# Shorter sorted lists in the first step, key projection moved to the wide PSUM buffers, and input loads split into two groups

A Trainium2 kernel in raw Bass, reviewed for correctness before it was run.

## The reference

~~~python
import numpy as np
import jax
import jax.numpy as jnp
def _softmax(x, axis=-1):
    return jax.nn.softmax(x, axis=axis)
def _gelu(x):
    return jax.nn.gelu(x, approximate=True)
def _silu(x):
    return jax.nn.silu(x)
def _sigmoid(x):
    return jax.nn.sigmoid(x)
def _layernorm(x, axis=-1, eps=1e-05):
    m = jnp.mean(x, axis=axis, keepdims=True)
    v = jnp.var(x, axis=axis, keepdims=True)
    return (x - m) / jnp.sqrt(v + eps)
def _scatter_add(tgt, idx, src, axis=0):
    return tgt.at[idx].add(src)
def _segment_sum(src, seg, n):
    return jax.ops.segment_sum(src, seg, n)
kernel_name = 'mk_adj_resnorm_d1_adj_r2_8183cb'
def setup_inputs(seed: int=0):
    np.random.seed(seed)
    _w = jnp.asarray
    def _rec_inputs():
        import jax
        import jax.numpy as jnp
        _gk = jax.random.key(seed)
        x = -0.0005207 + 1.001 * jax.random.normal(jax.random.fold_in(_gk, 1), (4096, 128), jnp.float32)
        _w = (1.0 + jnp.arange(4096, dtype=jnp.float32)) ** (-0.5)
        _w = _w / _w.mean()
        _pij = jnp.clip(0.000976562 * _w[:, None] * _w[None, :], 0.0, 1.0)
        _a = jax.random.uniform(jax.random.fold_in(_gk, 2), (4096, 4096)) < _pij
        _a = jnp.logical_or(_a, jnp.eye(4096, dtype=bool))
        _af = _a.astype(jnp.float32)
        _af = _af * jax.random.uniform(jax.random.fold_in(_gk, 3), (4096, 4096), jnp.float32, 0.05, 1)
        adj = _af
        return (x, adj)
    x, adj = _rec_inputs()
    def _L0_gnn_setup():
        import jax, jax.numpy as jnp
        import numpy as np
        D_IN = 128
        D_ATTN = 64
        STEPS = 2
        TOP_P = 0.9
        TAU = 1.0
        LN_EPS = 1e-05
        N_NODES = 4096
        def _top_p_attention(X, W1, W2, W3):
            q = X @ W1.T @ W2.T
            k = X @ W3.T
            logits = q @ k.T / TAU
            probs = jax.nn.softmax(logits, axis=-1)
            idx = jnp.argsort(-probs, axis=-1)
            sp = jnp.take_along_axis(probs, idx, axis=-1)
            cs = jnp.cumsum(sp, axis=-1)
            keep_sorted = cs - sp < TOP_P
            rows = jnp.arange(probs.shape[0])[:, None]
            mask = jnp.zeros(probs.shape, dtype=bool).at[rows, idx].set(keep_sorted)
            A = probs * mask
            return A / jnp.maximum(A.sum(-1, keepdims=True), 1e-12)
        key = jax.random.key(seed)
        ks = jax.random.split(key, 8)
        N, d, da, steps = (N_NODES, D_IN, D_ATTN, STEPS)
        X = jax.random.normal(ks[0], (N, d), dtype=jnp.float32)
        S = jax.random.uniform(ks[1], (N, N), dtype=jnp.float32)
        W1 = jax.random.normal(ks[2], (da, d), dtype=jnp.float32) / np.sqrt(d)
        W2 = jax.random.normal(ks[3], (da, da), dtype=jnp.float32) / np.sqrt(da)
        W3 = jax.random.normal(ks[4], (da, d), dtype=jnp.float32) / np.sqrt(d)
        U1 = jax.random.normal(ks[5], (steps, d, d), dtype=jnp.float32) / np.sqrt(d)
        U2 = jax.random.normal(ks[6], (steps, d, d), dtype=jnp.float32) / np.sqrt(d)
        ln_g = jnp.ones((d,), dtype=jnp.float32)
        ln_b = jnp.zeros((d,), dtype=jnp.float32)
        return {'X': X, 'S': S, 'W1': W1, 'W2': W2, 'W3': W3, 'U1': U1, 'U2': U2, 'ln_g': ln_g, 'ln_b': ln_b}
    _L0_gnn_all = _L0_gnn_setup()
    _L0_gnn_in = {k: v for k, v in _L0_gnn_all.items() if k in ('W1', 'W2', 'W3', 'U1', 'U2', 'ln_g', 'ln_b')}
    del _L0_gnn_all
    return {'x': x, 'adj': adj, 'L0_gnn_W1': _L0_gnn_in['W1'], 'L0_gnn_W2': _L0_gnn_in['W2'], 'L0_gnn_W3': _L0_gnn_in['W3'], 'L0_gnn_U1': _L0_gnn_in['U1'], 'L0_gnn_U2': _L0_gnn_in['U2'], 'L0_gnn_ln_g': _L0_gnn_in['ln_g'], 'L0_gnn_ln_b': _L0_gnn_in['ln_b']}
def reference(x, adj, L0_gnn_W1, L0_gnn_W2, L0_gnn_W3, L0_gnn_U1, L0_gnn_U2, L0_gnn_ln_g, L0_gnn_ln_b):
    import jax
    import jax.numpy as jnp
    def _L0_gnn_ref(X, S, W1, W2, W3, U1, U2, ln_g, ln_b):
        import jax, jax.numpy as jnp
        import numpy as np
        D_IN = 128
        D_ATTN = 64
        STEPS = 2
        TOP_P = 0.9
        TAU = 1.0
        LN_EPS = 1e-05
        N_NODES = 4096
        def _top_p_attention(X, W1, W2, W3):
            q = X @ W1.T @ W2.T
            k = X @ W3.T
            logits = q @ k.T / TAU
            probs = jax.nn.softmax(logits, axis=-1)
            idx = jnp.argsort(-probs, axis=-1)
            sp = jnp.take_along_axis(probs, idx, axis=-1)
            cs = jnp.cumsum(sp, axis=-1)
            keep_sorted = cs - sp < TOP_P
            rows = jnp.arange(probs.shape[0])[:, None]
            mask = jnp.zeros(probs.shape, dtype=bool).at[rows, idx].set(keep_sorted)
            A = probs * mask
            return A / jnp.maximum(A.sum(-1, keepdims=True), 1e-12)
        N = X.shape[0]
        R = S + jnp.eye(N, dtype=X.dtype)
        R = R / R.sum(-1, keepdims=True)
        Z = jnp.zeros_like(X)
        Xf = X
        Xa = X
        for n in range(STEPS):
            A = _top_p_attention(Xa, W1, W2, W3)
            Xf = R @ Xf
            Xa = A @ Xa
            Z = Z + Xf @ U1[n].T + Xa @ U2[n].T
        h = X + Z
        mu = h.mean(-1, keepdims=True)
        var = jnp.mean((h - mu) ** 2, axis=-1, keepdims=True)
        return (h - mu) / jnp.sqrt(var + LN_EPS) * ln_g + ln_b
    x = _layernorm(x + _L0_gnn_ref(x, adj, L0_gnn_W1, L0_gnn_W2, L0_gnn_W3, L0_gnn_U1, L0_gnn_U2, L0_gnn_ln_g, L0_gnn_ln_b), axis=-1)
    return x
_drawn_inputs = setup_inputs
def setup_inputs(seed=0):
    import zlib
    import numpy as np
    out = dict(_drawn_inputs(seed))
    spreads = {'L0_gnn_ln_g': (1.0, 0.2), 'L0_gnn_ln_b': (0.0, 0.1)}
    factors = {}
    for name, (base, spread) in spreads.items():
        noise = np.random.default_rng([zlib.crc32(name.encode()), seed]).standard_normal(out[name].shape)
        drawn = base * np.exp(spread * noise) if base else spread * noise
        out[name] = jnp.asarray(drawn.astype(out[name].dtype))
    for name, factor in factors.items():
        out[name] = (out[name] * factor).astype(out[name].dtype)
    return out
~~~

## The kernel before

This version passed the check below.

Parts that the change does not touch are left out, as marked.

~~~python
import math
from contextlib import ExitStack
import concourse.bass as bass
from concourse import mybir
FP32 = mybir.dt.float32
FP32R = mybir.dt.float32r
BF16 = mybir.dt.bfloat16
INT32 = mybir.dt.int32
ALU = mybir.AluOpType
ACT = mybir.ActivationFunctionType
AX = mybir.AxisListType
def gnn_kernel(
    nc: bass.Bass,
    x: bass.AP,
    xT: bass.AP,
    adj: bass.AP,
    adjT: bass.AP,
    w1: bass.AP,
    w2T: bass.AP,
    w3T: bass.AP,
    u1T: bass.AP,
    u2T: bass.AP,
# ... lines 23 to 25 left out
):
    N, D = x.shape
    DA = w1.shape[0]
    STEPS = u1T.shape[1]
    P = 128
    T = N // P
    BI = adjT.shape[3]
    NB = N // BI
    TB = BI // P
    JT = N // P
    UNIT = 1024
    NU = N // UNIT
    UB = TB * NU
    MU = JT // 2
    CHUNK = 256
    CU = UNIT // CHUNK
    NC8 = NU * CU * 8
    TOP = 64
    ROUNDS = TOP // 8
    SORTS = 2 * ROUNDS
    NS = SORTS // (NU * CU)
    JQ = JT // 4
    assert JT == 2 * UB
    TOP_P = 0.9
    LN_EPS = 1e-5
    SPAN = 10.75
    assert (1 - TOP_P) / N > 2.0 ** -15.5
    FIRST = 10
    FINE = 23
    FLOOR = -20.0
    NONE = 1 << 20
    LOWEST = -1e30
    ctx = ExitStack()
    with ctx:
        def sb(name, shape, dt=FP32):
            return ctx.enter_context(nc.sbuf_tensor(name, shape, dt))
        def pb(name, shape, dt=FP32):
            return ctx.enter_context(nc.psum_tensor(name, shape, dt))
        def sem(name):
            return ctx.enter_context(nc.semaphore(name))
        xa_dram = nc.dram_tensor("xa_dram", [N, D], FP32, kind="Internal").ap()
        list_dram = [nc.dram_tensor(f"list_dram{s}", [N + P, 2], INT32, kind="Internal").ap() for s in range(STEPS)]
        cut_dram = [nc.dram_tensor(f"cut_dram{s}", [N, 1], FP32, kind="Internal").ap() for s in range(STEPS)]
        norm_dram = [nc.dram_tensor(f"norm_dram{s}", [P * T, 1], FP32, kind="Internal").ap() for s in range(STEPS)]
# ... lines 70 to 88 left out
        wq = sb("wq", [D, P])
        wk = sb("wk", [D, P])
        w1_sb = sb("w1_sb", [DA, D])
        w2T_sb = sb("w2T_sb", [DA, DA])
        u_sb = sb("u_sb", [D, 2, STEPS, D])
        gain = sb("gain", [P, D])
        shift = sb("shift", [P, D])
        ident = sb("ident", [P, P])
        ones = sb("ones", [P, P])
        before = sb("before", [P, P])
        ids = sb("ids", [P, T, 2], INT32)
        fresh = sb("fresh", [P, (T + 1) * 2], INT32)
        cand = sb("cand", [P, 2, NC8])
        top = sb("top", [P, TB, TOP])
        rel_prob = sb("rel_prob", [P, 2, TB, TOP])
        cum_keep = sb("cum_keep", [P, 2, TB, TOP])
        rel, prob, cum, keep = rel_prob[:, 0], rel_prob[:, 1], cum_keep[:, 0], cum_keep[:, 1]
        restart = sb("restart", [P, TB, TOP])
        c8 = sb("c8", [P, TB])
        c8r = sb("c8r", [P, TB])
        mx = sb("mx", [P, TB])
        umax = sb("umax", [P, T * NU])
        usum = sb("usum", [P, T * NU])
        ud = sb("ud", [P, UB])
        ue = sb("ue", [P, UB])
        target = sb("target", [P, TB])
        low = sb("low", [P, TB])
# ... lines 116 to 119 left out
        hard = sb("hard", [P, TB])
        tally = sb("tally", [P, 2 * TB])
        s4 = sb("s4", [P, TB])
        base = sb("base", [P, 1])
        place = sb("place", [P, T], INT32)
        ncut = sb("ncut", [P, T])
        norm = sb("norm", [P, T])
        rinv = sb("rinv", [P, T])
        count = sb("count", [P, 1], INT32)
        assert 2 * TB * TOP == BI
        cutA = rel_prob[:].rearrange("p o t k -> p (o t k)")
        cutB = cum_keep[:].rearrange("p o t k -> p (o t k)")
        cuth = sb("cuth", [DA + 2, BI], FP32R)
        sign = sb("sign", [DA + 2, 1])
        xg = sb("xg", [P, D])
        gid = sb("gid", [P, 2], INT32)
        gid_out = sb("gid_out", [P, 2], INT32)
        href = sb("href", [P, 1])
        href_out = sb("href_out", [P, 1])
        hsum = sb("hsum", [P, 2, NU])
        htotal = sb("htotal", [P, 1])
        htarget = sb("htarget", [P, 1])
# ... lines 142 to 164 left out
            return mq[rows, bass.ds(i % 2, 1), 1, :].rearrange("p o c -> p (o c)")
        rowexp = adj_in[:].rearrange("p h a b -> p h (a b)")
        rest = ebuf[:, 0:N // UNIT, :].rearrange("p a b -> p (a b)")
        psL = [pb(f"psL{b}", [P, UNIT]) for b in range(3)]
        psO = pb("psO", [P, BI])
        psT = pb("psT", [P, TB, D])
        psQ = psT[:].rearrange("p t d -> p (t d)")
        psS = psQ
        loaded = sem("loaded")
        ready = sem("ready")
        pool_c = sem("pool_c")
        met = sem("met")
        chain_p = sem("chain_p")
        w_ps, w_sb, z_sb = sem("w_ps"), sem("w_sb"), sem("z_sb")
        chain_v = sem("chain_v")
        stats_v = sem("stats_v")
        sorted_v = sem("sorted_v")
        chain_a = sem("chain_a")
        wiped = sem("wiped")
        stored = sem("stored")
        def step_sems(s):
            names = ["k_ps", "k_act", "k_dve"]
            for phase in ("r", "m"):
                names += [f"{phase}_{name}" for name in (
                    "q_ps", "q_hi", "q_lo",
                    "l_ps", "exp_done",
                    "o_sb", "n_ps", "y_sb",
# ... lines 192 to 196 left out
                      "h_flag", "h_flags", "h_mid", "h_log", "h_cut", "h_norm", "h_out", "h_done"]
            names += ["norm_in", "cut_in", "cut_used", "masked", "mixed"]
            names += ["xa_out"] if s < STEPS - 1 else ["var_sb", "normed", "res_sb"]
            names += ["adj_added", "colsum", "rows_ps", "rows_sb"] if s == 0 else []
            signals = {name: sem(f"{name}{s}") for name in names}
            signals["adj_in"] = [sem(f"adj_in{s}_{k}") for k in range(2)]
            return signals
        S = [step_sems(s) for s in range(STEPS)]
        block = ctx.enter_context(nc.Block())
        LOADS = 10
        def cols(i, w=BI):
            return bass.ds(i * w, w)
        def buffer(k, units):
            return 1 if k == units - 1 and units % 3 == 1 else k % 3
        def user_before(k, units):
            before = [b for b in range(-units, k) if buffer(b % units, units) == buffer(k, units)]
            return before[-1]
        def slot(k, units):
            return k * units // 16
        def features(s):
            return xn if s == 0 else xa
        def flows(s):
            return xn if s == 0 else xf
        @block.sync
        def _(sp):
            for dst, src in ((xn[:], x.rearrange("(t p) d -> p t d", p=P)), (xaT[:], xT), (w1_sb[:], w1),
                             (w2T_sb[:], w2T), (wk[:, 0:DA], w3T), (wk[:, DA:P], w3T), (u_sb[:, 0], u1T),
                             (u_sb[:, 1], u2T), (gain[:], ln_g), (shift[:], ln_b)):
                sp.dma_start(dst, src).then_inc(loaded, 16)
            sp.wait_ge(ready, 1)
            for s in range(STEPS):
                sp.dma_start(list_dram[s].rearrange("(p t) c -> p (t c)", p=P), fresh[:]).then_inc(wiped, 16)
            for s in range(STEPS):
                g = S[s]
                def rank_loads(i, first):
                    for r in range(4):
                        if not (first and r < 2):
                            sp.wait_ge(g["adj_used"], i * 4 + r - 1)
                            if s == 0:
                                sp.wait_ge(g["adj_added"], i * 4 + r - 1)
                        sp.dma_start(adj_in[:, r % 2], adjT[i, :, r * JQ:(r + 1) * JQ, :]).then_inc(g["adj_in"][r % 2], 16)
                rank_loads(0, True)
                with sp.Fori(1, NB) as i:
                    rank_loads(i, False)
                sp.wait_ge(g["h_done"], 1)
                sp.dma_start(norm[:], norm_dram[s].rearrange("(p t) o -> p (t o)", p=P)).then_inc(g["norm_in"], 16)
                def mix_loads(i, first):
                    if not first:
                        sp.wait_ge(g["cut_used"], i)
                    rows = cut_dram[s].rearrange("n o -> o n")[:, bass.ds(i * BI, BI)]
                    sp.dma_start(cutA[DA:DA + 1, :], rows).then_inc(g["cut_in"], 16)
                    sp.dma_start(cutA[DA + 1:DA + 2, :], rows).then_inc(g["cut_in"], 16)
                    sp.dma_start(cutB[DA + 1:DA + 2, :], rows).then_inc(g["cut_in"], 16)
                def mix_store(i):
                    if s < STEPS - 1:
                        sp.wait_ge(g["m_y_sb"], i + 1)
                        sp.dma_start(xa_dram[bass.ds(i * BI, BI), :].rearrange("(t p) d -> p t d", p=P),
                                     xa[:, bass.ds(i * TB, TB), :]).then_inc(g["xa_out"], 16)
                    else:
                        sp.wait_ge(g["res_sb"], i + 1)
                        sp.dma_start(out[bass.ds(i * BI, BI), :].rearrange("(t p) d -> p t d", p=P),
                                     t1[:]).then_inc(stored, 16)
# ... lines 259 to 264 left out
                mix_store(NB - 1)
            sp.wait_ge(stored, 16 * NB + 16)
        @block.gpsimd
        def _(pool):
# ... lines 269 to 290 left out
            for s in range(STEPS):
                g = S[s]
                source = x if s == 0 else xa_dram
                if s == 0:
                    pool.wait_ge(wiped, 16 * STEPS)
                def add_columns(i):
                    if i > 0:
# ... lines 298 to 349 left out
                with pool.Fori(0, tiles) as c:
                    pool.wait_ge(g["h_x"], c * 32 + 32)
                    pool.wait_ge(g["h_xt"], c + 1)
                    pool.wait_ge(g["h_exp"], c * NU + NU)
                    pool.sem_inc(met, 1)
                    link(nc.gpsimd.tensor_copy(gid_out[:], gid[:]))
# ... lines 356 to 370 left out
                if s == STEPS - 1:
# ... lines 372 to 377 left out
                    with pool.Fori(0, NB) as i:
                        pool.sem_clear(chain_p)
                        chain[0] = 0
                        for ln in range(2):
                            pool.wait_ge(g["var_sb"], i * 2 + ln + 1)
                            chained(nc.gpsimd.tensor_tensor(rstd[:], var[:], power[:], ALU.pow))
                            last = nc.gpsimd.tensor_tensor(t1b, t1b, rstd[:].unsqueeze(2).to_broadcast([P, TB, D]), ALU.mult)
                            if ln == 0:
                                chained(last)
                                chained(nc.gpsimd.tensor_tensor(t1b, t1b, gain[:].unsqueeze(1).to_broadcast([P, TB, D]), ALU.mult))
                                chained(nc.gpsimd.tensor_tensor(t1b, t1b, shift[:].unsqueeze(1).to_broadcast([P, TB, D]), ALU.add))
                                nc.gpsimd.tensor_tensor(t1b, t1b, xn[:, bass.ds(i * TB, TB), :], ALU.add).then_inc(g["normed"], 1)
                            else:
                                last.then_inc(g["res_sb"], 1)
        @block.tensor
        def _(pe):
            pe.wait_ge(loaded, 16 * LOADS)
            nc.tensor.matmul(psQ[:, 0:DA], w1_sb[:], w2T_sb[:], start=True, stop=True).then_inc(w_ps, 1)
            pe.wait_ge(w_sb, 1)
            pe.wait_ge(ready, 2)
            for s in range(STEPS):
                g = S[s]
                xs, fs = features(s), flows(s)
                if s > 0:
                    pe.wait_ge(S[s - 1]["m_z_add"], NB)
                nc.tensor.matmul(psQ, wk[:], xaT[:, 0:BI], start=True, stop=True).then_inc(g["k_ps"], 1)
                with pe.Fori(1, NB) as i:
                    pe.wait_ge(g["k_dve"], i)
                    nc.tensor.matmul(psQ, wk[:], xaT[:, cols(i)], start=True, stop=True).then_inc(g["k_ps"], 1)
                pe.wait_ge(g["k_dve"], NB)
                def finish_transpose(ph, i):
                    pe.wait_ge(g[f"{ph}_o_sb"], i + 1)
                    for t in range(TB):
                        last = nc.tensor.transpose(psT[:, t, :], oT[:, t * P:(t + 1) * P], ident[:])
                    last.then_inc(g[f"{ph}_n_ps"], 1)
                def finish_back(ph, i):
                    pe.wait_ge(g[f"{ph}_y_sb"], i + 1)
                    for t in range(TB):
                        last = nc.tensor.transpose(psT[:, t, :], yn[:, t, :], ident[:])
                    last.then_inc(g[f"{ph}_yt_ps"], 1)
                def finish_u(ph, i):
                    pe.wait_ge(g[f"{ph}_yt_sb"], i + 1)
                    for t in range(TB):
                        last = nc.tensor.matmul(psT[:, t, :], yT[:, t * P:(t + 1) * P],
                                                u_sb[:, 0 if ph == "r" else 1, s, :], start=True, stop=True)
                    last.then_inc(g[f"{ph}_z_ps"], 1)
                def rank_q(i):
                    nc.tensor.matmul(psQ, wq[:], xaT[:, cols(i)], start=True, stop=True).then_inc(g["r_q_ps"], 1)
                def rank_block(i, prev, more):
                    def adj_with(k):
                        few, many = (0, 1, 1, 1), 3
                        counts = few + (many,) * (UB // 2) + (2, 1, 1, 1)
                        assert len(counts) == UB and sum(counts) == JT
                        return range(sum(counts[:k]), sum(counts[:k + 1]))
                    def adj_part(j):
                        r = j // JQ
                        if j % JQ == 0:
                            pe.wait_ge(g["adj_in"][r % 2], (i * 2 + r // 2) * 16 + 16)
                        last = nc.tensor.matmul(psO[:], fs[:, j, :], adj_in[:, r % 2, j % JQ, :],
                                                start=(j == 0), stop=(j == JT - 1))
                        if j % JQ == JQ - 1:
                            last.then_inc(g["adj_used"], 1)
                    pe.wait_ge(g["r_q_lo"], i + 1)
                    for t in range(TB):
                        if t == TB - 1:
                            pe.wait_ge(g["r_q_lo2"], i + 1)
                        for u in range(NU):
                            k = t * NU + u
                            if k == UB - 2 and more:
                                if prev is not None:
                                    pe.wait_ge(g["st_tally"], prev + 1)
                                rank_q(i + 1)
                            if not (prev is None and user_before(k, UB) < 0):
                                pe.wait_ge(g["r_exp_done"], i * UB + user_before(k, UB) + 1)
                            for hb in range(2):
                                c = (u * 2 + hb) * BI
                                o = psL[buffer(k, UB)][:, hb * BI:(hb + 1) * BI]
                                nc.tensor.matmul(o, qA[:, t * P:(t + 1) * P], kA[:, c:c + BI], start=True, stop=False)
                                last = nc.tensor.matmul(o, qB[0:DA, t * P:(t + 1) * P], kB[0:DA, c:c + BI],
                                                        start=False, stop=True)
                            last.then_inc(g["r_l_ps"], 1)
                            if prev is not None:
                                if k == slot(2, UB):
# ... lines 461 to 478 left out
                def row_sums(i):
                    pe.wait_ge(g["colsum"], i + 1)
                    for t in range(TB):
                        for c in range(2):
                            last = nc.tensor.matmul(psS[:, t:t + 1], colsum[:, c, t * P:(t + 1) * P], ones[:, 0:1],
                                                    start=(c == 0), stop=(c == 1))
                    last.then_inc(g["rows_ps"], 1)
                def ranks(i):
                    pe.wait_ge(g["st_hard"], i + 1)
                    nc.tensor.matmul(psS[:, 0:TB], before[:], hard[:], start=True, stop=True)
                    nc.tensor.matmul(psS[:, TB:2 * TB], ones[:], hard[:], start=True, stop=True).then_inc(g["st_before"], 1)
                rank_q(0)
                rank_block(0, None, True)
                with pe.Fori(1, NB - 1) as i:
                    rank_block(i, i - 1, True)
                rank_block(NB - 1, NB - 2, False)
                pe.wait_ge(g["st_tally"], NB - 1)
                if s == 0:
                    row_sums(NB - 1)
                    pe.wait_ge(g["rows_sb"], NB)
                finish_transpose("r", NB - 1)
                finish_back("r", NB - 1)
# ... lines 501 to 505 left out
                def prepare(n):
                    pe.wait_ge(g["h_x"], n * 32 + 32)
                    nc.tensor.transpose(psT[:, 0, :], xg[:], ident[:]).then_inc(g["h_xt"], 1)
                    pe.wait_ge(g["h_xts"], n + 1)
                    nc.tensor.matmul(psQ[:, 0:P], wq[:], oT[:, 0:P], start=True, stop=True).then_inc(g["h_q"], 1)
                    pe.wait_ge(g["h_qlo"], n + 1)
                    for u in range(NU):
                        if u >= 3:
                            pe.wait_ge(g["h_exp"], n * NU + u - 2)
                        for hb in range(2):
                            cc = (u * 2 + hb) * BI
                            o = psL[u % 3][:, hb * BI:(hb + 1) * BI]
                            nc.tensor.matmul(o, qA[:, 0:P], kA[:, cc:cc + BI], start=True, stop=False)
                            last = nc.tensor.matmul(o, qB[0:DA, 0:P], kB[0:DA, cc:cc + BI], start=False, stop=True)
                        last.then_inc(g["h_l"], 1)
                    pe.wait_ge(g["h_exp"], n * NU + NU)
                prepare(0)
                with pe.Fori(0, tiles) as c:
                    prepare(c + 1)
                    pe.wait_ge(g["h_flag"], c + 1)
                    nc.tensor.matmul(psS[:, 0:1], ones[:], hflag[:], start=True, stop=True).then_inc(g["h_flags"], 1)
                    pe.wait_ge(g["h_mid"], c + 1)
                def mix_q(i):
                    nc.tensor.matmul(psQ, wq[:], xaT[:, cols(i)], start=True, stop=True).then_inc(g["m_q_ps"], 1)
                def mix_block(i, prev, more):
                    def logits(u):
                        if not (prev is None and user_before(u, MU) < 0):
                            pe.wait_ge(g["m_exp_done"], i * MU + user_before(u, MU) + 1)
                        for hb in range(2):
# ... lines 535 to 537 left out
                            last = nc.tensor.matmul(o, kB[:, j * P:(j + 1) * P], mqB(i, slice(0, DA + 2)),
                                                    start=False, stop=True)
                        last.then_inc(g["m_l_ps"], 1)
                    pe.wait_ge(g["m_q_lo"], i + 1)
                    for u in range(MU):
# ... lines 543 to 560 left out
                def weigh(i, u):
                    pe.wait_ge(g["masked"], i * MU + u + 1)
                    for hb in range(2):
                        j = 2 * u + hb
                        last = nc.tensor.matmul(psO[:], xs[:, j, :], ekept[:, u % 2, hb * BI:(hb + 1) * BI],
                                                start=(j == 0), stop=(j == JT - 1))
                    last.then_inc(g["mixed"], 1)
                LAG = 2
                mix_q(0)
# ... lines 570 to 577 left out
                finish_back("m", NB - 1)
                finish_u("m", NB - 1)
        @block.scalar
        def _(act):
            act.wait_ge(w_ps, 1)
            nc.scalar.copy(wq[:, 0:DA], psQ[:, 0:DA])
            nc.scalar.copy(wq[:, DA:P], psQ[:, 0:DA]).then_inc(w_sb, 1)
            for s in range(STEPS):
                g = S[s]
                with act.Fori(0, NB) as i:
                    act.wait_ge(g["k_ps"], i + 1)
                    nc.scalar.copy(kA[:, cols(i)], psQ)
                    nc.scalar.copy(kB[0:DA, cols(i)], psQ[0:DA, :]).then_inc(g["k_act"], 1)
                def q_hi(ps, sb_, i, first=0, last=TB):
                    act.wait_ge(ps, i + 1)
                    nc.scalar.copy(qA[:, first * P:last * P], psQ[:, first * P:last * P]).then_inc(sb_, 1)
                def o_copy(ph, i):
                    if ph == "r":
                        act.wait_ge(g["adj_used"], i * 4 + 4)
                    else:
                        act.wait_ge(g["mixed"], i * MU + MU)
                    nc.scalar.copy(oT[:], psO[:]).then_inc(g[f"{ph}_o_sb"], 1)
                def y_copy(ph, i):
                    act.wait_ge(g[f"{ph}_yt_ps"], i + 1)
                    src = psT[:, :, :].rearrange("p t d -> p (t d)")
                    if ph == "m" and s < STEPS - 1:
                        nc.scalar.copy(xaT[:, cols(i)], src)
                    nc.scalar.copy(yT[:], src).then_inc(g[f"{ph}_yt_sb"], 1)
                def stats_prob(i):
                    act.wait_ge(g["st_rel"], i + 1)
                    nc.scalar.activation(ue[:], ud[:], ACT.Exp)
                    nc.scalar.activation(prob[:], rel[:], ACT.Exp).then_inc(g["st_prob"], 1)
                def stats_half(i):
                    act.wait_ge(g["st_half"], i + 1)
                    nc.scalar.activation(ehalf[:], half[:], ACT.Exp).then_inc(g["st_ehalf"], 1)
                def rank_block(i, prev, more):
                    for t in range(TB):
                        for u in range(NU):
                            k = t * NU + u
                            if prev is not None and k == slot(4, UB):
                                stats_prob(prev)
                            act.wait_ge(g["umax"], i * UB + k + 1)
                            ps = psL[buffer(k, UB)]
                            nc.scalar.activation(ps[:], ps[:], ACT.Exp, bias=umax[:, bass.ds(i * UB + k, 1)],
# ... lines 622 to 633 left out
                q_hi(g["r_q_ps"], g["r_q_hi"], 0, 0, TB - 1)
                act.wait_ge(g["r_q_lo"], 1)
                q_hi(g["r_q_ps"], g["r_q_hi2"], 0, TB - 1, TB)
                rank_block(0, None, True)
# ... lines 638 to 642 left out
                stats_half(NB - 1)
                act.wait_ge(g["counted"], 1)
                tiles = act.value_load(count[0:1, 0:1], min_val=1, max_val=T)
                def prepare(n):
                    act.wait_ge(g["h_xt"], n + 1)
                    nc.scalar.copy(oT[:, 0:P], psT[:, 0, :]).then_inc(g["h_xts"], 1)
                    act.wait_ge(g["h_q"], n + 1)
                    nc.scalar.copy(qA[:, 0:P], psQ[:, 0:P]).then_inc(g["h_qhi"], 1)
                    act.wait_ge(g["h_x"], n * 32 + 32)
                    turn = n % 2
                    for u in range(NU):
                        act.wait_ge(g["h_l"], n * NU + u + 1)
                        nc.scalar.activation(rowexp[:, bass.ds(turn, 1), u * UNIT:(u + 1) * UNIT].rearrange("p o a -> p (o a)"),
                                             psL[u % 3][:], ACT.Exp, bias=href[:], scale=1.0,
                                             accum_out=hsum[:, bass.ds(turn, 1), u]).then_inc(g["h_exp"], 1)
                prepare(0)
                with act.Fori(0, tiles) as c:
                    prepare(c + 1)
                    act.wait_ge(g["h_mid"], c + 1)
                    act.wait_ge(g["h_ref"], c + 1)
                    nc.scalar.activation(hlog[:], hmid[:], ACT.Ln).then_inc(g["h_log"], 1)
                    act.wait_ge(g["h_log"], c + 1)
                    nc.scalar.activation(hcut[:], hlog[:], ACT.Identity, bias=href_out[:], scale=-1.0).then_inc(g["h_cut"], 1)
                def mix_block(i, prev, more):
                    for u in range(MU):
                        act.wait_ge(g["m_l_ps"], i * MU + u + 1)
                        if not (prev is None and u < 2):
                            act.wait_ge(g["masked"], i * MU + u - 1)
                        nc.scalar.activation(eraw[:, u % 2, :], psL[buffer(u, MU)][:], ACT.Exp).then_inc(g["m_exp_done"], 1)
                        if prev is not None and u == 1:
                            o_copy("m", prev)
# ... lines 674 to 677 left out
                def mix_q_hi(i):
                    act.wait_ge(g["m_q_ps"], i + 1)
                    nc.scalar.copy(mqA(i), psQ).then_inc(g["m_q_hi"], 1)
                mix_q_hi(0)
                mix_block(0, None, True)
# ... lines 683 to 688 left out
        def _(dve):
# ... lines 690 to 697 left out
                ins.then_inc(chain_v, 1)
                dve.wait_ge(chain_v, linked[0])
            def arrived(sem_, value):
                dve.wait_ge(sem_, value)
                dve.sem_inc(chain_v, 1)
                linked[0] += 1
            v = nc.vector
            fresh_chain()
            dve.sem_inc(stored, 16)
            dve.wait_ge(loaded, 16 * LOADS)
            dve.wait_ge(ready, 2)
            v.tensor_copy(z[:], xn[:])
            v.memset(oT[:, 0:1], 1.0)
            v.memset(restart[:], 1.0)
            v.memset(t1[:], 1.0)
            link(v.memset(base[:], 0.0))
            v.memset(restart[:, :, 0:1], 0.0)
            link(v.tensor_copy(kB[DA:DA + 2, :].rearrange("p (b c) -> p b c", c=BI),
                               t1[DA:DA + 2, :, :].rearrange("p t d -> p (t d)").unsqueeze(1).to_broadcast([2, NB, BI])))
            for s in range(STEPS):
                g = S[s]
                with dve.Fori(0, NB) as i:
                    dve.wait_ge(g["k_act"], i + 1)
                    v.tensor_tensor(kA[DA:P, cols(i)], psQ[DA:P, :], kA[DA:P, cols(i)].bitcast(FP32),
                                    ALU.subtract).then_inc(g["k_dve"], 1)
                def bc(ap, n):
                    return ap.unsqueeze(2).to_broadcast([P, TB, n])
                def q_lo(hi, lo, i, first, last):
                    dve.wait_ge(hi, i + 1)
                    c = slice(first * P, last * P)
                    v.tensor_tensor(qB[0:DA, c], psQ[0:DA, c], qA[0:DA, c].bitcast(FP32), ALU.subtract).then_inc(lo, 1)
                def z_add(ph, i):
                    dve.wait_ge(g[f"{ph}_z_ps"], i + 1)
                    zb = z[:, bass.ds(i * TB, TB), :]
                    v.tensor_tensor(zb, psT[:], zb, ALU.add).then_inc(g[f"{ph}_z_add"], 1)
                STEPS_REL, STEPS_FLOW, STEPS_CUT, STEPS_PLACE = 4, 3, 20, 10
                def stats_step(i, n):
                    if s == STEPS - 1 and n == STEPS_REL + 2:
                        return
                    if stepped[0] > 0:
# ... lines 738 to 848 left out
                def stats_with(m):
# ... lines 850 to 857 left out
                    return range(STEPS_REL + n_first + min(STEPS_PLACE, 3 * m // 2),
                                 STEPS_REL + n_first + min(STEPS_PLACE, 3 * (m + 1) // 2))
                def sort_step(t, n):
                    c = cand[:, t % 2, :]
                    if n > 0:
# ... lines 863 to 873 left out
                def rank_block(i, prev, more):
# ... lines 875 to 879 left out
                    for t in range(TB):
                        for u in range(NU):
                            k = t * NU + u
                            arrived(g["r_l_ps"], i * UB + k + 1)
                            for c in range(CU):
                                at = (u * CU + c) * 8
                                last = v.max(cand[:, t % 2, at:at + 8], psL[buffer(k, UB)][:, c * CHUNK:(c + 1) * CHUNK])
                                if c == CU - 1:
                                    linked[0] += 1
                                    last.then_inc(chain_v, 1)
                                if prev is not None or t > 0:
                                    for n in range(NS):
                                        sort_step((t - 1) % TB, (u * CU + c) * NS + n)
                                if prev is not None:
                                    for n in stats_with(k * CU + c):
                                        stats_step(prev, n)
                            dve.wait_ge(chain_v, linked[0])
                            at = u * CU * 8
                            v.tensor_reduce(umax[:, bass.ds(i * UB + k, 1)],
                                            cand[:, t % 2, at:at + CU * 8].rearrange("p (c e) -> p c e", e=8)[:, :, 0],
                                            AX.X, ALU.max, negate=True).then_inc(g["umax"], 1)
                            if u == NU - 1:
                                sort_over()
                                if t == 0 and prev is not None:
                                    for n in range(STEPS_REL):
                                        stats_step(prev, n)
                                    stats_over()
                            if prev is not None and k == UB - 3:
                                stats_over()
                                dve.sem_inc(g["st_place"], 1)
                            if k == UB - 3 and more:
                                q_lo(g["r_q_hi"], g["r_q_lo"], i + 1, 0, TB - 1)
                            if k == 1 and prev is not None and s == 0:
                                row_sums(prev)
                            if k == 0 and prev is not None:
                                q_lo(g["r_q_hi2"], g["r_q_lo2"], i, TB - 1, TB)
                q_lo(g["r_q_hi"], g["r_q_lo"], 0, 0, TB - 1)
                q_lo(g["r_q_hi2"], g["r_q_lo2"], 0, TB - 1, TB)
                rank_block(0, None, True)
                with dve.Fori(1, NB - 1) as i:
                    rank_block(i, i - 1, True)
                rank_block(NB - 1, NB - 2, False)
                for n in range(SORTS):
                    sort_step(TB - 1, n)
                sort_over()
                if s == 0:
                    row_sums(NB - 1)
# ... lines 927 to 931 left out
                dve.sem_inc(g["st_place"], 1)
                link(v.tensor_scalar(s4[:, 0:1], base[:], 0.5 * P - 0.5, 1.0 / P, ALU.add, ALU.mult))
                link(v.tensor_scalar(count[:], s4[:, 0:1], 1.0, None, ALU.max))
                link(v.memset(base[:], 0.0))
                dve.sem_inc(g["counted"], 1)
                tiles = dve.value_load(count[0:1, 0:1], min_val=1, max_val=T)
                def prepare(n):
                    dve.wait_ge(g["h_qhi"], n + 1)
                    v.tensor_tensor(qB[0:DA, 0:P], psQ[0:DA, 0:P], qA[0:DA, 0:P].bitcast(FP32), ALU.subtract).then_inc(g["h_qlo"], 1)
                few = top[:].rearrange("p t k -> p (t k)")[:, 0:NC8]
                factor = [math.exp(SPAN / 2 ** k) for k in range(FINE + 1)]
                def above(weights, out):
                    link(v.scalar_tensor_tensor(out=out, in0=weights, scalar=htry[:], in1=weights,
                                                op0=ALU.is_ge, op1=ALU.mult, accum_out=habove[:]))
                def below(weights, out):
                    link(v.scalar_tensor_tensor(out=out, in0=weights, scalar=htry[:], in1=weights,
                                                op0=ALU.is_lt, op1=ALU.mult, accum_out=hrest[:]))
                def bisect(weights, out, target, k, last):
                    above(weights, out)
                    up = factor[k] if last else factor[k + 1]
                    link(v.tensor_scalar(hstep[:], habove[:], target[:], up - up / factor[k], ALU.is_ge, ALU.mult))
                    link(v.scalar_tensor_tensor(out=htry[:], in0=hstep[:], scalar=up / factor[k], in1=htry[:],
# ... lines 954 to 1021 left out
                def attend_y(i):
# ... lines 1023 to 1026 left out
                    dve.sem_inc(g["m_y_sb"], 1)
                def center(src, dst):
                    link(v.tensor_reduce(mean[:], src, AX.X, ALU.add))
                    link(v.tensor_scalar(mean[:], mean[:], 1.0 / D, None, ALU.mult))
# ... lines 1031 to 1080 left out
BI = 512
def kernel(x, adj, L0_gnn_W1, L0_gnn_W2, L0_gnn_W3, L0_gnn_U1, L0_gnn_U2, L0_gnn_ln_g, L0_gnn_ln_b):
# ... lines 1083 to 1101 left out
    for name, a in arrays.items():
        a = np.ascontiguousarray(a)
        sent[f"in_{name}"] = a
        args.append(nc.dram_tensor(f"in_{name}", a.shape, mybir.dt.from_np(a.dtype), kind="ExternalInput").ap())
    result = nc.dram_tensor("out", (n, d), FP32, kind="ExternalOutput").ap()
# ... lines 1107 to 1110 left out
~~~

## The change

The first attention step is peaked, so 32 sorted candidates per row replace 64 there, which halves the sort work. The second step keeps 64, and rows that 32 entries do not settle go to the existing exact path. The key projection now runs through the three 1024-column `psL` buffers in four unrolled units, so the tensor, scalar and vector engines overlap where eight passes over one bank had serialised them. The weights and `xaT` load first under `loaded_first`. The waits for `xn`, `u_sb`, `gain` and `shift`, and the copy into `z`, move to where those tensors are first needed.

~~~diff
--- before.py
+++ after.py
@@ -39,12 +39,10 @@
     MU = JT // 2
     CHUNK = 256
     CU = UNIT // CHUNK
     NC8 = NU * CU * 8
-    TOP = 64
-    ROUNDS = TOP // 8
-    SORTS = 2 * ROUNDS
-    NS = SORTS // (NU * CU)
+    TOPS = [32] + [64] * (STEPS - 1)
+    MOST = max(TOPS)
     JQ = JT // 4
     assert JT == 2 * UB
     TOP_P = 0.9
     LN_EPS = 1e-5
@@ -98,13 +96,12 @@
         before = sb("before", [P, P])
         ids = sb("ids", [P, T, 2], INT32)
         fresh = sb("fresh", [P, (T + 1) * 2], INT32)
         cand = sb("cand", [P, 2, NC8])
-        top = sb("top", [P, TB, TOP])
-        rel_prob = sb("rel_prob", [P, 2, TB, TOP])
-        cum_keep = sb("cum_keep", [P, 2, TB, TOP])
-        rel, prob, cum, keep = rel_prob[:, 0], rel_prob[:, 1], cum_keep[:, 0], cum_keep[:, 1]
-        restart = sb("restart", [P, TB, TOP])
+        top_sb = sb("top", [P, TB * MOST])
+        rel_prob = sb("rel_prob", [P, 2, TB * MOST])
+        cum_keep = sb("cum_keep", [P, 2, TB * MOST])
+        restarts = [sb(f"restart{s}", [P, TB, TOPS[s]]) for s in range(STEPS)]
         c8 = sb("c8", [P, TB])
         c8r = sb("c8r", [P, TB])
         mx = sb("mx", [P, TB])
         umax = sb("umax", [P, T * NU])
@@ -125,11 +122,11 @@
         ncut = sb("ncut", [P, T])
         norm = sb("norm", [P, T])
         rinv = sb("rinv", [P, T])
         count = sb("count", [P, 1], INT32)
-        assert 2 * TB * TOP == BI
-        cutA = rel_prob[:].rearrange("p o t k -> p (o t k)")
-        cutB = cum_keep[:].rearrange("p o t k -> p (o t k)")
+        assert 2 * TB * MOST == BI
+        cutA = rel_prob[:].rearrange("p o k -> p (o k)")
+        cutB = cum_keep[:].rearrange("p o k -> p (o k)")
         cuth = sb("cuth", [DA + 2, BI], FP32R)
         sign = sb("sign", [DA + 2, 1])
         xg = sb("xg", [P, D])
         gid = sb("gid", [P, 2], INT32)
@@ -170,17 +167,17 @@
         psT = pb("psT", [P, TB, D])
         psQ = psT[:].rearrange("p t d -> p (t d)")
         psS = psQ
         loaded = sem("loaded")
+        loaded_first = sem("loaded_first")
         ready = sem("ready")
         pool_c = sem("pool_c")
         met = sem("met")
         chain_p = sem("chain_p")
-        w_ps, w_sb, z_sb = sem("w_ps"), sem("w_sb"), sem("z_sb")
+        w_ps, w_sb = sem("w_ps"), sem("w_sb")
         chain_v = sem("chain_v")
         stats_v = sem("stats_v")
         sorted_v = sem("sorted_v")
-        chain_a = sem("chain_a")
         wiped = sem("wiped")
         stored = sem("stored")
         def step_sems(s):
             names = ["k_ps", "k_act", "k_dve"]
@@ -202,9 +199,9 @@
             signals["adj_in"] = [sem(f"adj_in{s}_{k}") for k in range(2)]
             return signals
         S = [step_sems(s) for s in range(STEPS)]
         block = ctx.enter_context(nc.Block())
-        LOADS = 10
+        LOADS_FIRST, LOADS = 5, 5
         def cols(i, w=BI):
             return bass.ds(i * w, w)
         def buffer(k, units):
             return 1 if k == units - 1 and units % 3 == 1 else k % 3
@@ -212,16 +209,20 @@
             before = [b for b in range(-units, k) if buffer(b % units, units) == buffer(k, units)]
             return before[-1]
         def slot(k, units):
             return k * units // 16
+        def sorted_views(s):
+            return [flat[:, 0:TB * TOPS[s]].rearrange("p (t k) -> p t k", k=TOPS[s]) for flat in (
+                top_sb, rel_prob[:, 0], rel_prob[:, 1], cum_keep[:, 0], cum_keep[:, 1])]
         def features(s):
             return xn if s == 0 else xa
         def flows(s):
             return xn if s == 0 else xf
         @block.sync
         def _(sp):
-            for dst, src in ((xn[:], x.rearrange("(t p) d -> p t d", p=P)), (xaT[:], xT), (w1_sb[:], w1),
-                             (w2T_sb[:], w2T), (wk[:, 0:DA], w3T), (wk[:, DA:P], w3T), (u_sb[:, 0], u1T),
+            for dst, src in ((w1_sb[:], w1), (w2T_sb[:], w2T), (wk[:, 0:DA], w3T), (wk[:, DA:P], w3T), (xaT[:], xT)):
+                sp.dma_start(dst, src).then_inc(loaded_first, 16)
+            for dst, src in ((xn[:], x.rearrange("(t p) d -> p t d", p=P)), (u_sb[:, 0], u1T),
                              (u_sb[:, 1], u2T), (gain[:], ln_g), (shift[:], ln_b)):
                 sp.dma_start(dst, src).then_inc(loaded, 16)
             sp.wait_ge(ready, 1)
             for s in range(STEPS):
@@ -390,22 +391,24 @@
                             else:
                                 last.then_inc(g["res_sb"], 1)
         @block.tensor
         def _(pe):
-            pe.wait_ge(loaded, 16 * LOADS)
+            pe.wait_ge(loaded_first, 16 * LOADS_FIRST)
             nc.tensor.matmul(psQ[:, 0:DA], w1_sb[:], w2T_sb[:], start=True, stop=True).then_inc(w_ps, 1)
             pe.wait_ge(w_sb, 1)
             pe.wait_ge(ready, 2)
             for s in range(STEPS):
                 g = S[s]
                 xs, fs = features(s), flows(s)
                 if s > 0:
                     pe.wait_ge(S[s - 1]["m_z_add"], NB)
-                nc.tensor.matmul(psQ, wk[:], xaT[:, 0:BI], start=True, stop=True).then_inc(g["k_ps"], 1)
-                with pe.Fori(1, NB) as i:
-                    pe.wait_ge(g["k_dve"], i)
-                    nc.tensor.matmul(psQ, wk[:], xaT[:, cols(i)], start=True, stop=True).then_inc(g["k_ps"], 1)
-                pe.wait_ge(g["k_dve"], NB)
+                for u in range(NU):
+                    if u >= 3:
+                        pe.wait_ge(g["k_dve"], u - 2)
+                    for hb in range(2):
+                        last = nc.tensor.matmul(psL[u % 3][:, hb * BI:(hb + 1) * BI], wk[:],
+                                                xaT[:, (2 * u + hb) * BI:(2 * u + hb + 1) * BI], start=True, stop=True)
+                    last.then_inc(g["k_ps"], 1)
                 def finish_transpose(ph, i):
                     pe.wait_ge(g[f"{ph}_o_sb"], i + 1)
                     for t in range(TB):
                         last = nc.tensor.transpose(psT[:, t, :], oT[:, t * P:(t + 1) * P], ident[:])
@@ -436,8 +439,10 @@
                         last = nc.tensor.matmul(psO[:], fs[:, j, :], adj_in[:, r % 2, j % JQ, :],
                                                 start=(j == 0), stop=(j == JT - 1))
                         if j % JQ == JQ - 1:
                             last.then_inc(g["adj_used"], 1)
+                    if prev is None:
+                        pe.wait_ge(loaded, 16 * LOADS)
                     pe.wait_ge(g["r_q_lo"], i + 1)
                     for t in range(TB):
                         if t == TB - 1:
                             pe.wait_ge(g["r_q_lo2"], i + 1)
@@ -487,8 +492,9 @@
                     pe.wait_ge(g["st_hard"], i + 1)
                     nc.tensor.matmul(psS[:, 0:TB], before[:], hard[:], start=True, stop=True)
                     nc.tensor.matmul(psS[:, TB:2 * TB], ones[:], hard[:], start=True, stop=True).then_inc(g["st_before"], 1)
                 rank_q(0)
+                pe.wait_ge(g["k_dve"], NU)
                 rank_block(0, None, True)
                 with pe.Fori(1, NB - 1) as i:
                     rank_block(i, i - 1, True)
                 rank_block(NB - 1, NB - 2, False)
@@ -583,12 +589,14 @@
             nc.scalar.copy(wq[:, 0:DA], psQ[:, 0:DA])
             nc.scalar.copy(wq[:, DA:P], psQ[:, 0:DA]).then_inc(w_sb, 1)
             for s in range(STEPS):
                 g = S[s]
-                with act.Fori(0, NB) as i:
-                    act.wait_ge(g["k_ps"], i + 1)
-                    nc.scalar.copy(kA[:, cols(i)], psQ)
-                    nc.scalar.copy(kB[0:DA, cols(i)], psQ[0:DA, :]).then_inc(g["k_act"], 1)
+                top, rel, prob, cum, keep = sorted_views(s)
+                for u in range(NU):
+                    c = slice(u * UNIT, (u + 1) * UNIT)
+                    act.wait_ge(g["k_ps"], u + 1)
+                    nc.scalar.copy(kA[:, c], psL[u % 3][:])
+                    nc.scalar.copy(kB[0:DA, c], psL[u % 3][0:DA, :]).then_inc(g["k_act"], 1)
                 def q_hi(ps, sb_, i, first=0, last=TB):
                     act.wait_ge(ps, i + 1)
                     nc.scalar.copy(qA[:, first * P:last * P], psQ[:, first * P:last * P]).then_inc(sb_, 1)
                 def o_copy(ph, i):
@@ -703,23 +711,27 @@
                 linked[0] += 1
             v = nc.vector
             fresh_chain()
             dve.sem_inc(stored, 16)
-            dve.wait_ge(loaded, 16 * LOADS)
             dve.wait_ge(ready, 2)
-            v.tensor_copy(z[:], xn[:])
             v.memset(oT[:, 0:1], 1.0)
-            v.memset(restart[:], 1.0)
+            for restart in restarts:
+                v.memset(restart[:], 1.0)
             v.memset(t1[:], 1.0)
             link(v.memset(base[:], 0.0))
-            v.memset(restart[:, :, 0:1], 0.0)
+            for restart in restarts:
+                v.memset(restart[:, :, 0:1], 0.0)
             link(v.tensor_copy(kB[DA:DA + 2, :].rearrange("p (b c) -> p b c", c=BI),
                                t1[DA:DA + 2, :, :].rearrange("p t d -> p (t d)").unsqueeze(1).to_broadcast([2, NB, BI])))
             for s in range(STEPS):
                 g = S[s]
-                with dve.Fori(0, NB) as i:
-                    dve.wait_ge(g["k_act"], i + 1)
-                    v.tensor_tensor(kA[DA:P, cols(i)], psQ[DA:P, :], kA[DA:P, cols(i)].bitcast(FP32),
+                top, rel, prob, cum, keep = sorted_views(s)
+                restart, TOP = restarts[s], TOPS[s]
+                SORTS = 2 * TOP // 8
+                for u in range(NU):
+                    c = slice(u * UNIT, (u + 1) * UNIT)
+                    dve.wait_ge(g["k_act"], u + 1)
+                    v.tensor_tensor(kA[DA:P, c], psL[u % 3][DA:P, :], kA[DA:P, c].bitcast(FP32),
                                     ALU.subtract).then_inc(g["k_dve"], 1)
                 def bc(ap, n):
                     return ap.unsqueeze(2).to_broadcast([P, TB, n])
                 def q_lo(hi, lo, i, first, last):
@@ -887,10 +899,11 @@
                                 if c == CU - 1:
                                     linked[0] += 1
                                     last.then_inc(chain_v, 1)
                                 if prev is not None or t > 0:
-                                    for n in range(NS):
-                                        sort_step((t - 1) % TB, (u * CU + c) * NS + n)
+                                    m = u * CU + c
+                                    for n in range(m * SORTS // (NU * CU), (m + 1) * SORTS // (NU * CU)):
+                                        sort_step((t - 1) % TB, n)
                                 if prev is not None:
                                     for n in stats_with(k * CU + c):
                                         stats_step(prev, n)
                             dve.wait_ge(chain_v, linked[0])
@@ -913,8 +926,11 @@
                                 row_sums(prev)
                             if k == 0 and prev is not None:
                                 q_lo(g["r_q_hi2"], g["r_q_lo2"], i, TB - 1, TB)
                 q_lo(g["r_q_hi"], g["r_q_lo"], 0, 0, TB - 1)
+                if s == 0:
+                    dve.wait_ge(loaded, 16 * LOADS)
+                    link(v.tensor_copy(z[:], xn[:]))
                 q_lo(g["r_q_hi2"], g["r_q_lo2"], 0, TB - 1, TB)
                 rank_block(0, None, True)
                 with dve.Fori(1, NB - 1) as i:
                     rank_block(i, i - 1, True)
@@ -937,9 +953,9 @@
                 tiles = dve.value_load(count[0:1, 0:1], min_val=1, max_val=T)
                 def prepare(n):
                     dve.wait_ge(g["h_qhi"], n + 1)
                     v.tensor_tensor(qB[0:DA, 0:P], psQ[0:DA, 0:P], qA[0:DA, 0:P].bitcast(FP32), ALU.subtract).then_inc(g["h_qlo"], 1)
-                few = top[:].rearrange("p t k -> p (t k)")[:, 0:NC8]
+                few = top_sb[:, 0:NC8]
                 factor = [math.exp(SPAN / 2 ** k) for k in range(FINE + 1)]
                 def above(weights, out):
                     link(v.scalar_tensor_tensor(out=out, in0=weights, scalar=htry[:], in1=weights,
                                                 op0=ALU.is_ge, op1=ALU.mult, accum_out=habove[:]))
~~~

## The check

The check is the build for the chip, then a run in the instruction-level simulator with its race detector on. The run must end, and the outputs must be finite and agree with the reference within bounds. The ways it can end:

A. it passes
B. a data race: two accesses to the same memory (SBUF, PSUM or DRAM) that nothing orders, a PSUM bank conflict among them
C. a semaphore race: a wait that different increments can meet, or an increment or clear that is not ordered with a wait and can change what the wait sees
D. deadlock or hang: instructions wait on each other for ever, whether the build finds the cycle, the simulator stops, or the run times out
E. NaN or inf turns up in an output or on the way
F. wrong values: finite, but they differ from the reference by more than the check allows
G. a read of memory that was never written or still holds another tile's data, or an access out of bounds
H. the build refuses the kernel: no space, an operand or instruction that the hardware rules do not allow, or a check of the builder such as low-precision accumulation
I. the chip stops the program with an error

## The review, before the run

The sizes are N=4096, P=128, BI=512, TB=4, UNIT=1024, NU=4, CU=4, UB=16, NC8=128 and TOPS=[32, 64].

**`psL` in the key projection (highest risk).**
- Each `psL` buffer holds 1024 fp32, which is two banks. Each matmul fills one 512-column half with `start=True`.
- Units 0, 1 and 2 take separate buffers. Unit 3 returns to `psL[0]` after `pe.wait_ge(g["k_dve"], 1)`. The vector engine increments `k_dve` only after waiting on `k_act`, which sits on the second scalar copy, so both readers of unit 0 have finished.
- Scalar and vector never read one bank together, because the vector read of unit u waits for `k_act >= u + 1`.
- `rank_block(0, None, True)` writes `psL[0..2]` with no `r_exp_done` wait. The new `pe.wait_ge(g["k_dve"], NU)` stands before it, so the buffers are free and `kA`/`kB` are complete.
- In step 1 the last readers are the mix exponentials. Every `masked` wait in `weigh` needs them, and PE also waits for `m_z_add >= NB`.

**`psQ`.** `rank_q(0)` now runs before the key results are drained, but keys no longer use that bank. Its last users are closed by `w_sb` in step 0 and by `m_z_add` in step 1. The split `q_hi`/`q_lo` order is unchanged, and the `z` copy placed between touches no PSUM.

**Counts.** `k_ps`, `k_act` and `k_dve` each reach 4, and every visible wait asks for at most 4. `loaded_first` and `loaded` each get 5×16=80, and the waits ask for 80, so only full completion meets them. No cycle exists: PE unit 3 needs DVE unit 0, which needs ACT unit 0, which needs PE unit 0.

**Late loads.**
- PE waits on `loaded` in `rank_block(0)` before its first `fs` and before any `u_sb` use.
- DVE waits before `link(v.tensor_copy(z[:], xn[:]))`. The link completes the copy before any `z_add`, and `chain_v` only goes from 2 to 3.
- Pool uses `xn`, `gain` and `shift` only after `var_sb`, which is downstream of that DVE wait.

**`kA`/`kB`.** The ones in `kB[DA:DA+2]` and the scalar writes to `kB[0:DA]` are on disjoint partitions. In step 1 the scalar overwrite follows `k_ps`, which PE raises after all older matmuls.

**Sort schedule.** Step 0 has SORTS=8 and spreads `m * 8 // 16`, giving one sort step on each odd m and 0..7 exactly once. Step 1 gives one for each m, as before. Four rounds fill 32 entries and eight fill 64, so `top` is fully written.

**Views and uninitialised columns.**
- `sorted_views` gives contiguous `[P, 4, 32]` slices, and flattening them still merges.
- In step 0, columns 128:256 of each half of `rel_prob` and `cum_keep` are no longer written by the statistics. `cutA` rows DA and DA+1 and `cutB` row DA+1 are loaded whole by DMA.
- `cutB` row DA is not loaded. Its consumer is not shown, but old statistics there were arbitrary, so a correct hi/lo split must already clear that row. This closes by inference only and deserves the least trust.
- `few` is `top_sb[:, 0:128]`, inside 256 columns.

**Instruction legality.** The subtract has one PSUM input and one SBUF input. The Trainium skill's advanced-details page allows one instruction to read several PSUM banks, and the exponentials already span both banks of a `psL` buffer.

**Space.** The two `restart` tensors cost 1.5 KiB per partition against 1 KiB. The SBUF page of the Trainium skill gives about 208 KiB usable. The visible tensors plus likely hidden ones come to around 200 KiB, so 512 bytes probably fit. The semaphore count falls by one.

**Names.** `ROUNDS`, `NS`, `chain_a` and `z_sb` disappear, and no shown line still uses them. `top`, `rel` and the rest are rebound in the scalar and vector blocks, where they are used.

**Numerics.** A row unsettled by 32 entries becomes a hard row. The hard path is sized for all 4096 rows (`max_val=T`), so more hard rows cost time and not accuracy.

Chances: A 83%, B 4%, C 2%, D 2%, E 1%, F 2%, G 2%, H 4%, I 0%.
Forecast: A.

## The result

The version passed the check.

## Which parts matter

Each of these was run through the same check:

- the change without its part at lines 394 to 440 (from `pe.wait_ge(loaded, 16 * LOADS)`) of the kernel before: read memory that it had not written, or went out of bounds ("RuntimeError: Attempt to read data for psum tensor psL0 (id: 1) accessed memory that's uninitialized")

## Why

**Key projection through `psL`.** The matmuls, the scalar copies and the vector subtract had to move to the new buffers together.
- The run without the tensor-engine part (lines 394 to 440) shows this for the matmuls. It stopped with "Attempt to read data for psum tensor psL0 (id: 1) accessed memory that's uninitialized".
- That fits the code. The old matmul still raises `k_ps` after writing `psQ`, so `act.wait_ge(g["k_ps"], u + 1)` opens for u=0. Then `nc.scalar.copy(kA[:, c], psL[u % 3][:])` reads a `psL[0]` that nothing has written. The message names the tensor and not the instruction, so the reader is inferred.
- The first `k_ps` wait could be met in that run, but the memory behind it was not the memory read. The totals no longer agreed either: the old loop raises `k_ps` up to 8 times and waits for `k_dve` up to 8, while the new consumers stop at 4.

**Reuse of `psL[0]`.** Four units share three buffers, so only u=3 wraps. `pe.wait_ge(g["k_dve"], u - 2)` then asks for 1. The vector subtract of unit 0 supplies it, and that subtract follows `dve.wait_ge(g["k_act"], u + 1)`. Both readers of unit 0 are therefore done. With `u - 3` the wait would ask for 0, and the matmul could overwrite a buffer still being read. Not run.

**Handover to the logits.** The first rank block takes the three buffers with no `r_exp_done` wait. `pe.wait_ge(g["k_dve"], NU)` stands before it and asks for 4, which four units supply. `r_q_lo` is also raised after the subtracts in the vector engine's program order. Whether that wait alone would satisfy the check was not run. Left at `NB`, which is 8, the new wait would never be met, since `k_dve` now stops at 4. Not run.

**`psQ`.** `rank_q(0)` now runs before the keys are drained, which is safe because the keys no longer use that bank. `w_sb` closes its last use in step 0, and `S[s - 1]["m_z_add"]` at `NB` closes it in step 1.

**Split loads.** Each group has five transfers of 16, and each wait asks for 80, so only full arrival opens it.
- The first matmuls need `w1_sb`, `w2T_sb`, `wk` and `xaT`, and all four are in the first group.
- `xn` and `u_sb` are used by the tensor engine after `pe.wait_ge(loaded, 16 * LOADS)` in the first rank block.
- The vector engine waits on `loaded` before `link(v.tensor_copy(z[:], xn[:]))`, and the link completes `z` before any `z_add`.
- Dropping the vector engine's wait would let it read `xn` while it is still being loaded. Not run.

**Shorter lists.** In step 0, `m * SORTS // (NU * CU)` with SORTS=8 issues each of the steps 0 to 7 once over 16 values of m. Two steps per round give four rounds of eight, which fills 32 entries. Step 1 issues one step per m. `TOP`, `restart` and the views are rebound in each step before use, so sizes and tiles agree.

**What is not settled.**
- Row DA of `cutB` is not loaded by the shown DMAs, and in step 0 the views `cum` and `keep` no longer cover all of its columns. Its consumer is left out. The pass shows that the outputs were finite and agreed with the reference and that no bad read was reported; it does not show how that row is filled.
- The pass does not tell how many more rows take the exact path, nor whether the change is faster.
- The other parts were not left out one at a time.

## On a chip

The waits on the two load groups ask for the full count, which the Trainium skill's DMA page gives as the only value that means all data has landed, so chip timing should not break them. The PSUM page says a collision of two engines in one bank and quadrant ends with an error status and wrong data; in the key projection the code separates such accesses by semaphores attached to the producing instructions. Nothing shown here is a chip run, so Exp accuracy near the cut and the real speed stay open.

## The review in hindsight

The forecast was right. The deciding step was tracing the four key units over three `psL` buffers: "Unit 3 returns to `psL[0]` after `pe.wait_ge(g["k_dve"], 1)`", followed by the handover "The new `pe.wait_ge(g["k_dve"], NU)` stands before it". Counting `k_ps`, `k_act` and `k_dve` to 4 against every shown wait, with the check for a cycle, closed the hang on those three semaphores. The partial run failed on `psL0`, in the very area the review had put first.

Two steps were weaker than they read. Space was closed by an estimate, "The visible tensors plus likely hidden ones come to around 200 KiB", which is not a count; only the net growth of 512 bytes per partition was worked out from the code. "Pool uses `xn`, `gain` and `shift` only after `var_sb`" holds for the printed Pool lines, but the word "only" covers lines that are left out. The review rightly marked `cutB` row DA as closed by inference, and the pass does not show what its consumer does.

## What to carry to other kernels

When a stage moves to other buffers, move the producer and every consumer together, and check that each semaphore stands for the memory its waiter reads. In the partial run here the old matmul could still meet the first `k_ps` wait, and an unwritten PSUM buffer was read. When the trip count changes with the move, recompute every wait on the old semaphores, here from 8 to 4. When loads are split into groups, list the first use of each tensor on each engine and find the full-count wait in front of it.
